# A change to a kernel

A Trainium2 kernel in Tile. Each change is traced through the code before it is run; then its result is given, and at the end why.

## The inputs

From the reference program:

~~~python
kernel_name = 'mk_seq_preln_d1_jaxref_r8_f338ad'
_drawn_inputs = setup_inputs
def setup_inputs(seed: int=0):
    np.random.seed(seed)
    _w = jnp.asarray
    def _L0_attn_setup():
        import jax, jax.numpy as jnp
        import numpy as np
        B, S, E, H, D = (4, 256, 128, 16, 64)
        def _large_negative_number(dtype):
            return jnp.asarray(-0.7 * jnp.finfo(dtype).max, dtype=dtype)
        key = jax.random.key(seed)
        k1, k2, k3 = jax.random.split(key, 3)
        x = jax.random.normal(k1, (B, S, E), dtype=jnp.float32)
        qkv_w = jax.random.normal(k2, (E, H, 3 * D), dtype=jnp.float32) * (1.0 / np.sqrt(E))
        qkv_b = jnp.zeros((H, 3 * D), dtype=jnp.float32)
        out_w = jax.random.normal(k3, (H, D, E), dtype=jnp.float32) * (1.0 / np.sqrt(H * D))
        out_b = jnp.zeros((E,), dtype=jnp.float32)
        return {'x': x, 'qkv_w': qkv_w, 'qkv_b': qkv_b, 'out_w': out_w, 'out_b': out_b}
    _L0_attn_in = _L0_attn_setup()
    def _L0_ffn_setup():
        import jax, jax.numpy as jnp
        import numpy as np
        TOP_K = 2
        def _ffn(x, gw, uw, dw):
            return jax.nn.silu(x @ gw.T) * (x @ uw.T) @ dw.T
        key = jax.random.key(seed)
        ks = jax.random.split(key, 8)
        w = lambda k, shape: jax.random.normal(k, shape, jnp.float32) * 0.02
        return dict(x=jax.random.normal(ks[0], (4, 256, 128), jnp.float32), gate_w=w(ks[1], (8, 128)), expert_gate=w(ks[2], (8, 352, 128)), expert_up=w(ks[3], (8, 352, 128)), expert_down=w(ks[4], (8, 128, 352)), shared_gate=w(ks[5], (352, 128)), shared_up=w(ks[6], (352, 128)), shared_down=w(ks[7], (128, 352)))
    _L0_ffn_in = _L0_ffn_setup()
    _d = {'L0_attn_x': _L0_attn_in['x'], 'L0_attn_qkv_w': _L0_attn_in['qkv_w'], 'L0_attn_qkv_b': _L0_attn_in['qkv_b'], 'L0_attn_out_w': _L0_attn_in['out_w'], 'L0_attn_out_b': _L0_attn_in['out_b'], 'L0_ffn_gate_w': _L0_ffn_in['gate_w'], 'L0_ffn_expert_gate': _L0_ffn_in['expert_gate'], 'L0_ffn_expert_up': _L0_ffn_in['expert_up'], 'L0_ffn_expert_down': _L0_ffn_in['expert_down'], 'L0_ffn_shared_gate': _L0_ffn_in['shared_gate'], 'L0_ffn_shared_up': _L0_ffn_in['shared_up'], 'L0_ffn_shared_down': _L0_ffn_in['shared_down']}
    _x0 = _d['L0_attn_x']
    _d['L0_attn_x'] = jax.random.normal(jax.random.fold_in(jax.random.key(seed), 1), (1, 2048, 128), dtype=_x0.dtype)
    del _x0
    return _d
def setup_inputs(seed=0):
    import zlib
    import numpy as np
    out = dict(_drawn_inputs(seed))
    spreads = {'L0_attn_qkv_b': (0.0, 0.1), 'L0_attn_out_b': (0.0, 0.1)}
    factors = {'L0_ffn_gate_w': 8.0,
     'L0_ffn_expert_gate': 8.0,
     'L0_ffn_expert_up': 8.0,
     'L0_ffn_expert_down': 8.0,
     'L0_ffn_shared_gate': 5.962,
     'L0_ffn_shared_up': 5.923,
     'L0_ffn_shared_down': 5.963}
    for name, (base, spread) in spreads.items():
        noise = np.random.default_rng([zlib.crc32(name.encode()), seed]).standard_normal(out[name].shape)
        drawn = base * np.exp(spread * noise) if base else spread * noise
        out[name] = jnp.asarray(drawn.astype(out[name].dtype))
    for name, factor in factors.items():
        out[name] = (out[name] * factor).astype(out[name].dtype)
    return out
~~~

## The kernel

This version passes the check below.

~~~python
from contextlib import ExitStack
import concourse.bass as bass
import concourse.tile as tile
from concourse import mybir
from concourse._compat import with_exitstack
from concourse.bass import ts
from concourse.masks import make_identity
F32 = mybir.dt.float32
F32R = mybir.dt.float32r
BF16 = mybir.dt.bfloat16
AF = mybir.ActivationFunctionType
ALU = mybir.AluOpType
AX = mybir.AxisListType
P = 128
W = 512
F32_MAX = 3.4028234663852886e38
MASKED = -0.7 * F32_MAX
LN_EPS = 1e-5
@with_exitstack
def attention_then_moe(
    ctx: ExitStack,
    tc: tile.TileContext,
    x: bass.AP,
    qkv_w: bass.AP,
    qk_b: bass.AP,
    v_b: bass.AP,
    out_w: bass.AP,
    out_b: bass.AP,
    gate_w: bass.AP,
    w_gate: bass.AP,
    w_up: bass.AP,
    w_down: bass.AP,
    out: bass.AP,
):
    nc = tc.nc
    _, S, E = x.shape
    _, _, H, D = qkv_w.shape
    F, NX, _ = w_down.shape
    NE = NX - 1
    NT = S // P
    NP = H // 2
    NG = S // W
    NB = W // P
    SCALE = 1.0 / D**0.5
    FCH = [(f0, min(P, F - f0)) for f0 in range(0, F, P)]
    NFC = len(FCH)
    x2 = x.rearrange("b (t p) e -> p (b t) e", p=P)
    out2 = out.rearrange("b (t p) e -> p (b t) e", p=P)
    const = ctx.enter_context(tc.tile_pool(name="const", bufs=1))
    small = ctx.enter_context(tc.tile_pool(name="small", bufs=3))
    norm = ctx.enter_context(tc.tile_pool(name="norm", bufs=2))
    xr = const.tile([P, NT, E], F32, name="xr")
    for g in range(NG):
        nc.sync.dma_start(xr[:, ts(g, NB), :], x2[:, ts(g, NB), :])
    wh = const.tile([E, 3, H, D], F32R, name="wh")
    wl = const.tile([E, 3, H, D], F32R, name="wl")
    bqk = const.tile([P, 2, NP], F32, name="bqk")
    wo = const.tile([P, NP, E], F32, name="wo")
    gwT = const.tile([E, NE], F32, name="gwT")
    bvT = const.tile([P, NP], F32, name="bvT")
    ob = const.tile([P, E], F32, name="ob")
    ident = const.tile([P, P], F32, name="ident")
    make_identity(nc, ident)
    ones = const.tile([P, D], F32, name="ones")
    nc.vector.memset(ones, 1.0)
    mask = const.tile([P, W], F32, name="mask")
    nc.gpsimd.memset(mask, 0.0)
    nc.gpsimd.affine_select(
        out=mask[:, W - P :],
        in_=mask[:, W - P :],
        compare_op=ALU.is_ge,
        fill=MASKED,
        base=0,
        pattern=[[-1, P]],
        channel_multiplier=1,
    )
    enum = const.tile([P, NB, NE], F32, name="enum")
    for e in range(NE):
        nc.gpsimd.memset(enum[:, :, e : e + 1], float(e - NE))
    comb = const.tile([P, NT, NE], F32, name="comb")
    psum = ctx.enter_context(tc.tile_pool(name="psum", bufs=2, space=bass.MemoryType.PSUM))
    def bank(name):
        return psum.tile([P, W], F32, tag="m", name=name)
    def layernorm(g, tag):
        stats = small.tile([P, NB, 6], F32, tag="stats", name=f"stats_{tag}{g}")
        mv = small.tile([P, NB, 2], F32, tag="mv", name=f"mv_{tag}{g}")
        for t in range(NB):
            nc.vector.bn_stats(stats[:, t, :], xr[:, NB * g + t, :])
        for t in range(NB):
            nc.vector.bn_aggr(mv[:, t, :], stats[:, t, :])
        ve = small.tile([P, NB], F32, tag="ve", name=f"ve_{tag}{g}")
        nc.vector.tensor_scalar_add(ve, mv[:, :, 1], LN_EPS)
        rstd = small.tile([P, NB], F32, tag="rstd", name=f"rstd_{tag}{g}")
        nc.scalar.activation(rstd, ve, AF.Ln)
        nc.scalar.activation(rstd, rstd, AF.Exp, scale=-0.5)
        fix = small.tile([P, NB], F32, tag="fix", name=f"fix_{tag}{g}")
        nc.vector.tensor_mul(fix, rstd, rstd)
        nc.vector.tensor_mul(fix, fix, ve)
        nc.vector.tensor_scalar(fix, fix, -0.5, 1.5, ALU.mult, ALU.add)
        nc.vector.tensor_mul(rstd, rstd, fix)
        xn = norm.tile([P, NB, E], F32, tag="xn", name=f"xn_{tag}{g}")
        for t in range(NB):
            nc.vector.tensor_scalar(
                xn[:, t, :],
                xr[:, NB * g + t, :],
                mv[:, t, 0:1],
                rstd[:, t : t + 1],
                ALU.subtract,
                ALU.mult,
            )
        return xn
    def transposed(g, xn, tag):
        pt = bank(f"pt_{tag}{g}")
        for t in range(NB):
            nc.tensor.transpose(pt[:, ts(t, P)], xn[:, t, :], ident)
        return pt
    def route(g, zT):
        def t8(tag):
            return small.tile([P, NB, NE], F32, tag=tag, name=f"{tag}_{g}")
        def t1(tag):
            return small.tile([P, NB], F32, tag=tag, name=f"{tag}_{g}")
        def wide(t):
            return t.unsqueeze(2).to_broadcast([P, NB, NE])
        pr = bank(f"pr_{g}")
        for t in range(NB):
            nc.tensor.matmul(
                pr[:, ts(t, NE)], zT[:, ts(NB * g + t, P)], gwT, start=True, stop=True
            )
        lg = t8("lg")
        nc.vector.tensor_copy(lg.rearrange("p t e -> p (t e)"), pr[:, : NB * NE])
        def first_best(logits, k):
            best = t1(f"best{k}")
            nc.vector.tensor_reduce(best, logits, AX.X, ALU.max)
            eq = t8(f"eq{k}")
            nc.vector.tensor_tensor(eq, logits, wide(best), ALU.is_equal)
            nc.vector.tensor_mul(eq, eq, enum)
            low = t1(f"low{k}")
            nc.vector.tensor_reduce(low, eq, AX.X, ALU.min)
            hot = t8(f"hot{k}")
            nc.vector.tensor_tensor(hot, enum, wide(low), ALU.is_equal)
            return best, hot
        best, hot1 = first_best(lg, 1)
        rest = t8("rest")
        nc.vector.scalar_tensor_tensor(rest, hot1, -0.9 * F32_MAX, lg, ALU.mult, ALU.add)
        _, hot2 = first_best(rest, 2)
        nc.vector.tensor_add(hot1, hot1, hot2)
        pe = t8("pe")
        nc.vector.tensor_sub(pe, lg, wide(best))
        nc.scalar.activation(pe, pe, AF.Exp)
        tot = t1("tot")
        nc.vector.tensor_reduce(tot, pe, AX.X, ALU.add)
        nc.vector.reciprocal(tot, tot)
        nc.vector.tensor_mul(pe, pe, wide(tot))
        nc.vector.tensor_mul(pe, pe, hot1)
        top = t1("top")
        nc.vector.tensor_reduce(top, pe, AX.X, ALU.add)
        nc.vector.tensor_scalar_add(top, top, 1e-20)
        nc.vector.reciprocal(top, top)
        nc.vector.tensor_mul(comb[:, ts(g, NB), :], pe, wide(top))
    at = ExitStack()
    pool = at.enter_context(tc.tile_pool(name="attn", bufs=2))
    psp = at.enter_context(tc.tile_pool(name="psp", bufs=2, space=bass.MemoryType.PSUM))
    once = at.enter_context(tc.tile_pool(name="once", bufs=1))
    HW_ = 4
    wqs = {}
    for h0 in range(0, H, HW_):
        wqs[h0] = pool.tile([E, 3, HW_, D], F32, tag="wq", name=f"wq_{h0}")
        nc.scalar.dma_start(wqs[h0], qkv_w[:, :, h0 : h0 + HW_, :])
        if h0 == 0:
            nc.scalar.dma_start(bqk, qk_b)
    nc.sync.dma_start(wo, out_w.rearrange("(j two) d e -> (two d) j e", two=2))
    nc.sync.dma_start(bvT, v_b)
    nc.sync.dma_start(ob, out_b.partition_broadcast(P))
    nc.sync.dma_start(gwT, gate_w)
    xh = once.tile([E, S], F32R, name="xh")
    xl = once.tile([E, S], F32R, name="xl")
    def split_w(h0, eng):
        hs = slice(h0, h0 + HW_)
        nc.scalar.copy(wh[:, :, hs, :], wqs[h0])
        eng.tensor_sub(wl[:, :, hs, :], wqs[h0], wh[:, :, hs, :].bitcast(F32))
    Q = 32
    negs = []
    for r in range(2):
        neg = once.tile([P, NB, Q + 1], F32, name=f"neg{r}")
        nc.vector.memset(neg, 0.0)
        negs.append(neg)
    NK = NG + 2
    kts = []
    for r in range(NK):
        kt = once.tile([P, 4, W], F32R, name=f"kt{r}")
        for sl in (1, 3):
            nc.scalar.activation(
                kt[D : D + 1, sl, :], mask[D : D + 1, :], AF.Exp, scale=0.0
            )
        kts.append(kt)
    steps = [(j, g) for j in range(NP) for g in range(NG)]
    qts, vts = {}, {}
    def kt_of(j, g):
        return kts[(j * NG + g) % NK]
    def qk_half(s, which):
        j, g = steps[s]
        pq = bank(f"pq_{s}_{which}")
        cols = ts(g, W)
        hs = slice(2 * j, 2 * j + 2)
        nc.tensor.matmul(pq, wh[:, which, hs, :], xh[:, cols], start=True, stop=False)
        nc.tensor.matmul(pq, wh[:, which, hs, :], xl[:, cols], start=False, stop=False)
        nc.tensor.matmul(pq, wl[:, which, hs, :], xh[:, cols], start=False, stop=True)
        b = bqk[:, which, j : j + 1]
        up, dn = slice(0, D), slice(D, 2 * D)
        act = nc.scalar.activation
        def low(dst, rows, hi):
            nc.vector.scalar_tensor_tensor(
                dst, pq[rows], b[rows], hi.bitcast(F32), ALU.add, ALU.subtract
            )
        if which == 0:
            qt = pool.tile([P, 4, W], F32R, tag="qt", name=f"qt_{s}", bufs=3)
            qts[s] = qt
            act(qt[up, 0, :], pq[up], AF.Identity, bias=b[up])
            act(qt[dn, 2, :], pq[dn], AF.Identity, bias=b[dn])
            low(qt[dn, 0, :], up, qt[up, 0, :])
            low(qt[up, 2, :], dn, qt[dn, 2, :])
            act(qt[up, 1, :], pq[up], AF.Identity, bias=b[up])
            act(qt[up, 3, :], pq[dn], AF.Identity, bias=b[dn])
        else:
            kt = kt_of(j, g)
            act(kt[up, 0, :], pq[up], AF.Identity, bias=b[up])
            act(kt[dn, 2, :], pq[dn], AF.Identity, bias=b[dn])
            low(kt[up, 1, :], up, kt[up, 0, :])
            low(kt[up, 3, :], dn, kt[dn, 2, :])
            act(kt[dn, 0, :], pq[up], AF.Identity, bias=b[up])
            act(kt[up, 2, :], pq[dn], AF.Identity, bias=b[dn])
    def v_half(quad, g, half):
        if half == 0:
            vts[quad, g] = pool.tile([P, NB, 4 * D], F32, tag="vt", name=f"vt_{quad}_{g}", bufs=6)
        vt = vts[quad, g]
        pv = bank(f"pv_{quad}_{g}_{half}").rearrange("p (t c) -> p t c", t=2)
        hs = slice(4 * quad, 4 * quad + 4)
        for t in range(2):
            tok = ts(NB * g + 2 * half + t, P)
            nc.tensor.matmul(pv[:, t, :], xh[:, tok], wh[:, 2, hs, :], start=True, stop=False)
            nc.tensor.matmul(pv[:, t, :], xh[:, tok], wl[:, 2, hs, :], start=False, stop=False)
            nc.tensor.matmul(pv[:, t, :], xl[:, tok], wh[:, 2, hs, :], start=False, stop=True)
        nc.scalar.copy(vt[:, 2 * half : 2 * half + 2, :], pv)
    mxs = {}
    def max_units(s):
        j, g = steps[s]
        def unit(b, c):
            if (b, c) == (0, 0):
                mxs[s] = small.tile([P, 2, NB, NG], F32, tag="mx", name=f"mx_{s}")
            mx = mxs[s]
            last = c == g
            cw = (b + 1) * P if last else W
            for h in range(2):
                rows = slice(h * D, (h + 1) * D)
                sc = psp.tile([P, W], F32, tag="sm", name=f"sm_{s}_{b}_{c}_{h}")
                nc.tensor.matmul(
                    sc[:, :cw],
                    qts[s][rows, 2 * h, ts(b, P)],
                    kt_of(j, c)[rows, 2 * h, :cw],
                    start=True,
                    stop=True,
                )
                m = mx[:, h, b, c : c + 1]
                if last:
                    junk = pool.tile([P, W], BF16, tag="junk", name=f"junk_{s}_{b}_{h}")
                    nc.vector.tensor_tensor_reduce(
                        out=junk[:, :cw],
                        in0=sc[:, :cw],
                        in1=mask[:, W - cw :],
                        scale=1.0,
                        scalar=-F32_MAX,
                        op0=ALU.add,
                        op1=ALU.max,
                        accum_out=m,
                    )
                else:
                    nc.vector.tensor_reduce(m, sc, AX.X, ALU.max)
        def done():
            neg = negs[s % 2]
            nc.vector.tensor_reduce(
                neg[:, :, 0 : Q + 1 : Q],
                mxs[s][:, :, :, : g + 1].rearrange("p h b c -> p b h c"),
                AX.X,
                ALU.max,
                negate=True,
            )
            pm = bank(f"pm_{s}")
            for b in range(NB):
                nc.tensor.transpose(pm[: Q + 1, ts(b, P)], neg[:, b, :], ident)
            for h in range(2):
                nc.scalar.copy(qts[s][D : D + 1, 2 * h + 1, :], pm[Q * h : Q * h + 1, :])
        return [lambda b=b, c=c: unit(b, c) for b in range(NB) for c in range(g + 1)], done
    accs, probs, avs = {}, {}, {}
    def order_of(g):
        return [NB * g + t for t in range(NB)] + list(range(NB * g))
    def scores(s, i):
        j, g = steps[s]
        kb = order_of(g)[i]
        q0 = max(0, kb - NB * g) * P
        kt, kc = kt_of(j, kb // NB), ts(kb % NB, P)
        qt = qts[s]
        p = pool.tile(
            [P, 2, W], F32, tag="acc" if i == 0 else "p", name=f"p_{s}_{i}", bufs=2 if i == 0 else 4
        )
        for h in range(2):
            st = psp.tile([P, W], F32, tag="st", name=f"st_{s}_{i}_{h}")
            nc.tensor.matmul(
                st[:, q0:], kt[:, 2 * h, kc], qt[:, 2 * h, q0:], start=True, stop=False
            )
            nc.tensor.matmul(
                st[:, q0:],
                kt[: D + 1, 2 * h + 1, kc],
                qt[: D + 1, 2 * h + 1, q0:],
                start=False,
                stop=True,
            )
            nc.scalar.activation(p[:, h, q0:], st[:, q0:], AF.Exp, scale=SCALE)
        if kb >= NB * g:
            d = p[:, :, q0 : q0 + P]
            nc.gpsimd.affine_select(
                out=d,
                in_=d,
                compare_op=ALU.is_ge,
                fill=0.0,
                base=0,
                pattern=[[0, 2], [1, P]],
                channel_multiplier=-1,
            )
        probs[s, i] = p
        if i == 0:
            accs[s] = p
    def times_v(s, i):
        j, g = steps[s]
        kb = order_of(g)[i]
        n = len(order_of(g))
        q0 = max(0, kb - NB * g) * P
        if i == 0:
            avs[s] = psp.tile([P, W], F32, tag="av", name=f"av_{s}")
        av, p = avs[s], probs.pop((s, i))
        vt = vts[j // 2, kb // NB]
        for h in range(2):
            c0 = ((j % 2) * 2 + h) * D
            nc.tensor.matmul(
                av[h * D : (h + 1) * D, q0:],
                vt[:, kb % NB, c0 : c0 + D],
                p[:, h, q0:],
                start=(i == 0),
                stop=(i == n - 1),
            )
        if i > 0:
            acc = accs[s]
            nc.gpsimd.tensor_add(acc[:, 0, q0:], acc[:, 0, q0:], p[:, 0, q0:])
            nc.vector.tensor_add(acc[:, 1, q0:], acc[:, 1, q0:], p[:, 1, q0:])
    def finish(s):
        j, g = steps[s]
        acc, av = accs.pop(s), avs.pop(s)
        bc = bank(f"bc_{s}")
        for h in range(2):
            nc.tensor.matmul(bc[h * D : (h + 1) * D, :], ones, acc[:, h, :], start=True, stop=True)
        r = pool.tile([P, W], F32, tag="r", name=f"r_{s}")
        nc.scalar.activation(r, bc, AF.Ln)
        nc.scalar.activation(r, r, AF.Exp, scale=-1.0)
        u = pool.tile([P, W], F32, tag="u", name=f"u_{s}", bufs=1)
        nc.vector.tensor_mul(u, bc, r)
        nc.vector.scalar_tensor_tensor(u, u, 2.0, r, ALU.subtract, ALU.mult)
        aT = pool.tile([P, W], F32, tag="aT", name=f"aT_{s}")
        nc.vector.scalar_tensor_tensor(aT, av, -1.0, u, ALU.mult, ALU.mult)
        return aT
    def project(s, aT):
        j, g = steps[s]
        po = bank(f"po_{s}")
        for b in range(NB):
            nc.tensor.matmul(po[:, ts(b, P)], aT[:, ts(b, P)], wo[:, j, :], start=True, stop=True)
        nc.vector.tensor_add(
            xr[:, ts(g, NB), :], xr[:, ts(g, NB), :], po.rearrange("p (b e) -> p b e", b=NB)
        )
    for g in range(NG):
        xn = layernorm(g, "a")
        if g == 0:
            split_w(0, nc.vector)
        pt = transposed(g, xn, "a")
        nc.scalar.copy(xh[:, ts(g, W)], pt)
        nc.vector.tensor_sub(xl[:, ts(g, W)], pt, xh[:, ts(g, W)].bitcast(F32))
        if g < 2:
            qk_half(g, 0)
            qk_half(g, 1)
            for half in range(2):
                v_half(0, g, half)
        if g == 0:
            units, done = max_units(0)
            for u in units:
                u()
            done()
    for h0 in range(HW_, H, HW_):
        split_w(h0, nc.gpsimd)
    pb = bank("pb")
    for j in range(NP):
        if j % 4 == 0:
            bvw = pool.tile([P, 4, P], F32, tag="r", name=f"bvw_{j}")
            nc.vector.tensor_copy(bvw, bvT[:, j : j + 4].unsqueeze(2).to_broadcast([P, 4, P]))
        nc.tensor.matmul(
            pb[:, :E], bvw[:, j % 4, :], wo[:, j, :], start=(j == 0), stop=(j == NP - 1)
        )
    nc.vector.tensor_add(ob, ob, pb[:, :E])
    for g in range(NG):
        nc.gpsimd.tensor_add(
            xr[:, ts(g, NB), :], xr[:, ts(g, NB), :], ob.unsqueeze(1).to_broadcast([P, NB, E])
        )
    slots = [(s, i) for s, (j, g) in enumerate(steps) for i in range(NB * (g + 1))]
    LAG = 2
    todo = {}
    def at_slot(t, f):
        todo.setdefault(t, []).append(f)
    first = {}
    for t, (s, i) in enumerate(slots):
        first.setdefault(s, t)
    for s, (j, g) in enumerate(steps):
        n = NB * (g + 1)
        t0 = first[s]
        if s + 1 < len(steps):
            units, done = max_units(s + 1)
            room = max(1, n - 1)
            for k, u in enumerate(units):
                at_slot(t0 + k * room // len(units), u)
            at_slot(t0 + room - 1, done)
        if s + 2 < len(steps):
            s2 = s + 2
            j2, g2 = steps[s2]
            at_slot(t0 + 0, lambda s2=s2: qk_half(s2, 0))
            at_slot(t0 + 1, lambda s2=s2: qk_half(s2, 1))
            if j2 % 2 == 0:
                at_slot(t0 + 2, lambda j2=j2, g2=g2: v_half(j2 // 2, g2, 0))
                at_slot(t0 + 3, lambda j2=j2, g2=g2: v_half(j2 // 2, g2, 1))
        held = []
        te = t0 + n - 1 + LAG
        at_slot(te + 1, lambda s=s, held=held: held.append(finish(s)))
        at_slot(te + 2, lambda s=s, held=held: project(s, held[0]))
    for t in range(len(slots) + LAG + 3):
        if t < len(slots):
            scores(*slots[t])
        for f in todo.get(t, []):
            f()
        if 0 <= t - LAG < len(slots):
            times_v(*slots[t - LAG])
    at.close()
    ffn = ctx.enter_context(tc.tile_pool(name="ffn", bufs=2))
    psf = ctx.enter_context(tc.tile_pool(name="psf", bufs=2, space=bass.MemoryType.PSUM))
    wst = ctx.enter_context(tc.tile_pool(name="wst", bufs=2))
    zT = ffn.tile([E, S], F32, name="zT", bufs=1)
    zh = ffn.tile([E, S], F32R, name="zh", bufs=1)
    zl = ffn.tile([E, S], F32R, name="zl", bufs=1)
    for g in range(NG):
        xn = layernorm(g, "m")
        pt = transposed(g, xn, "m")
        cols = ts(g, W)
        nc.scalar.copy(zT[:, cols], pt)
        nc.scalar.copy(zh[:, cols], pt)
        nc.vector.tensor_sub(zl[:, cols], pt, zh[:, cols].bitcast(F32))
        route(g, zT)
    def weights(e):
        raw = wst.tile([E, 2, F], F32, tag="raw", name=f"raw_{e}")
        nc.sync.dma_start(raw[:, 0, :], w_gate[:, e, :])
        nc.sync.dma_start(raw[:, 1, :], w_up[:, e, :])
        wd = wst.tile([P, NFC, E], F32, tag="wd", name=f"wd_{e}")
        for c, (f0, fn) in enumerate(FCH):
            nc.sync.dma_start(wd[:fn, c, :], w_down[f0 : f0 + fn, e, :])
        eh = wst.tile([E, 2, F], F32R, tag="eh", name=f"eh_{e}")
        el = wst.tile([E, 2, F], F32R, tag="el", name=f"el_{e}")
        nc.gpsimd.tensor_copy(eh, raw)
        nc.gpsimd.tensor_sub(el, raw, eh.bitcast(F32))
        return eh, el, wd
    def hidden(g, e, eh, el):
        h = ffn.tile([P, NFC, W], F32, tag="h", name=f"h_{g}_{e}")
        cols = ts(g, W)
        for c, (f0, fn) in enumerate(FCH):
            pgu = []
            for k in range(2):
                pk = psf.tile([P, W], F32, tag=f"pgu{k}", name=f"pgu{k}_{g}_{e}_{c}")
                wgh, wgl = eh[:, k, f0 : f0 + fn], el[:, k, f0 : f0 + fn]
                nc.tensor.matmul(pk[:fn], wgh, zh[:, cols], start=True, stop=False)
                nc.tensor.matmul(pk[:fn], wgh, zl[:, cols], start=False, stop=False)
                nc.tensor.matmul(pk[:fn], wgl, zh[:, cols], start=False, stop=True)
                pgu.append(pk)
            sg = ffn.tile([P, W], F32, tag="sg", name=f"sg_{g}_{e}_{c}", bufs=3)
            nc.scalar.activation(sg[:fn], pgu[0][:fn], AF.Silu)
            nc.vector.tensor_mul(h[:fn, c, :], sg[:fn], pgu[1][:fn])
        return h
    def down(g, e, h, wd):
        py = psf.tile([P, NB, E], F32, tag="py", name=f"py_{g}_{e}")
        for t in range(NB):
            for c, (f0, fn) in enumerate(FCH):
                nc.tensor.matmul(
                    py[:, t, :],
                    h[:fn, c, ts(t, P)],
                    wd[:fn, c, :],
                    start=(c == 0),
                    stop=(c == NFC - 1),
                )
        if e == NE:
            nc.vector.tensor_add(xr[:, ts(g, NB), :], xr[:, ts(g, NB), :], py)
        else:
            for t in range(NB):
                b = NB * g + t
                nc.vector.scalar_tensor_tensor(
                    xr[:, b, :], py[:, t, :], comb[:, b, e : e + 1], xr[:, b, :], ALU.mult, ALU.add
                )
    experts = [NE, *range(NE)]
    order = [(e, g) for e in experts for g in range(NG)]
    held = None
    ws = {experts[0]: weights(experts[0])}
    for n, (e, g) in enumerate([*order, (None, None)]):
        now = None
        if e is not None:
            if g == 0:
                k = experts.index(e)
                if k + 1 < NX:
                    ws[experts[k + 1]] = weights(experts[k + 1])
            eh, el, wd = ws[e]
            now = (g, e, hidden(g, e, eh, el), wd)
        if held is not None:
            down(*held)
            if held[1] == experts[-1]:
                hg = held[0]
                nc.sync.dma_start(out2[:, ts(hg, NB), :], xr[:, ts(hg, NB), :])
        held = now
def _laid_out(a):
    import numpy as _np
    E, H, D3 = a["L0_attn_qkv_w"].shape
    D = D3 // 3
    b = a["L0_attn_qkv_b"].reshape(H // 2, 2, 3, D)
    def with_shared(experts, shared):
        return _np.concatenate([a[experts], a[shared][None]])
    return {
        "x": a["L0_attn_x"],
        "qkv_w": a["L0_attn_qkv_w"].reshape(E, H, 3, D).transpose(0, 2, 1, 3),
        "qk_b": b[:, :, :2].transpose(1, 3, 2, 0).reshape(2 * D, 2, H // 2),
        "v_b": b[:, :, 2].transpose(1, 2, 0).reshape(2 * D, H // 2),
        "out_w": a["L0_attn_out_w"],
        "out_b": a["L0_attn_out_b"],
        "gate_w": a["L0_ffn_gate_w"].transpose(1, 0),
        "w_gate": with_shared("L0_ffn_expert_gate", "L0_ffn_shared_gate").transpose(2, 0, 1),
        "w_up": with_shared("L0_ffn_expert_up", "L0_ffn_shared_up").transpose(2, 0, 1),
        "w_down": with_shared("L0_ffn_expert_down", "L0_ffn_shared_down").transpose(2, 0, 1),
    }
_OUTS = [((1, 2048, 128), "float32")]
def kernel(**inputs):
    import numpy as _np
    import concourse.bacc as _bacc
    import concourse.tile as _tile
    from concourse import mybir as _mybir
    from concourse.bass_utils import run_bass_kernel_spmd as _run
    nc = _bacc.Bacc("TRN2", target_bir_lowering=False, num_devices=1)
    arrays, args = {}, []
    for name, a in _laid_out({k: _np.asarray(v) for k, v in inputs.items()}).items():
        a = _np.ascontiguousarray(a)
        arrays[f"in_{name}_dram"] = a
        args.append(
            nc.dram_tensor(
                f"in_{name}_dram", a.shape, _mybir.dt.from_np(a.dtype), kind="ExternalInput"
            ).ap()
        )
    for i, (shape, dtype) in enumerate(_OUTS):
        dt = _mybir.dt.from_np(_np.dtype(dtype))
        args.append(nc.dram_tensor(f"out_{i}_dram", shape, dt, kind="ExternalOutput").ap())
    with _tile.TileContext(nc, schedule_with_timeline_sim=True) as tc:
        attention_then_moe(tc, *args)
    r = _run(nc, [arrays], core_ids=[0])
    got = tuple(r.results[0][f"out_{i}_dram"] for i in range(len(_OUTS)))
    return got[0]
~~~

## The check

Each version is built for the chip and then run in the instruction-level simulator with its race detector on. The run must end, and the outputs must be finite and agree with the reference within bounds. A version can fail by a data race, a semaphore race, a deadlock, NaN or inf, wrong values, a read of memory that it has not written, or a refusal by the build. The simulator fills memory that was never written with NaN and refuses most reads of bytes that still belong to an earlier tile. Tile gives a tile its slot at its first write; tiles of one tag take their slots in the order in which the code first writes them, while other ready work may be reordered; a deadlock over slots is found when the kernel is built.

## Change 1, to the kernel above

~~~diff
--- before.py
+++ after.py
@@ -59,6 +59,7 @@
     gwT = const.tile([E, NE], F32, name="gwT")
     bvT = const.tile([P, NP], F32, name="bvT")
     ob = const.tile([P, E], F32, name="ob")
+    nc.scalar.preload_act_table_set("natural_log_exp_and_others")
     ident = const.tile([P, P], F32, name="ident")
     make_identity(nc, ident)
     ones = const.tile([P, D], F32, name="ones")
@@ -562,7 +563,7 @@
     for i, (shape, dtype) in enumerate(_OUTS):
         dt = _mybir.dt.from_np(_np.dtype(dtype))
         args.append(nc.dram_tensor(f"out_{i}_dram", shape, dt, kind="ExternalOutput").ap())
-    with _tile.TileContext(nc, schedule_with_timeline_sim=True) as tc:
+    with _tile.TileContext(nc) as tc:
         attention_then_moe(tc, *args)
     r = _run(nc, [arrays], core_ids=[0])
     got = tuple(r.results[0][f"out_{i}_dram"] for i in range(len(_OUTS)))
~~~

### Trace

1. Hunks in order.
 - Hunk 1 adds `nc.scalar.preload_act_table_set("natural_log_exp_and_others")` after the `ob` declaration and before `ident`. It names no tile, pool tag, PSUM bank, semaphore, shape or index, and sits on the ScalarE stream.
 - Hunk 2 changes `_tile.TileContext(nc, schedule_with_timeline_sim=True)` to `_tile.TileContext(nc)`. It touches no buffer directly, only how ready instructions are ordered.

2. Operands of the added call. It has one argument, a set name. The Trainium skill, "ScalarE: Activation LUTs", lists this exact name as the set holding both exp and ln. The spelling agrees character for character. There is no SBUF or PSUM operand, so no dtype, alignment or partition rule applies, and no byte is read before it is written. How the builder implements the method is not printed.

3. Neighbours of the call on ScalarE. Before it, the printed code issues only `nc.sync.dma_start(xr...)` for g = 0..3, on another queue. After it come `nc.scalar.dma_start(wqs[h0], ...)` and `nc.scalar.dma_start(bqk, qk_b)`, then `nc.scalar.activation(kt[D : D + 1, sl, :], mask[D : D + 1, :], AF.Exp, scale=0.0)`. The load changes only the active tables, so the DMAs are unaffected, and the Exp finds its function in the set.

4. Can a later function miss the active set? Kernel functions are Ln, Exp, Identity, copy and Silu. In `layernorm`, `AF.Ln` then `AF.Exp` use the preloaded set. Identity and copy are fillers in every set by the same page. Silu in `hidden` is not named in this set. That page says a back-end pass puts a load before every activation needing one, so an explicit first load does not pin the set. If the scheduler interleaves `route`'s Exp with the first `hidden`'s Silu, the cost is extra loads rather than wrong tables, provided loads are placed after ordering; that placement code is not printed. Before the change, the same functions already required switches.

5. Could the call be hoisted or sunk by the scheduler? It has no tile dependency. Placed late, it would at worst switch the set in front of a Silu; whether load placement accounts for an explicit load is on an unseen line. It is early in program order and ready at once, so it should precede the first activation. Nothing printed pushes it past thousands of later instructions.

6. Hunk 2: do data orders survive? Dependencies are recorded per tile access before ordering, and semaphores are assigned after it. `xr` is written in `project` (`nc.vector.tensor_add`), by the gpsimd bias add, and read in `layernorm(g, "m")`; all are tracked accesses. The static `negs` and `kts` tiles carry write-after-read edges too. For s = 0, `kt_of(0,0)` is kts[0]; with NG = 4 and NK = 6, step 6 (j=1, g=2) reuses kts[0]. Its `qk_half(6, 1)` is queued at first[4]+1, after all of j=0's scores (steps 0 to 3) have been written in the code. Any ordering must keep those reads first.

7. Slot waits under another ordering. Tag "m" has 2 banks, "sm", "st" and "av" 2 each: 8 banks, the full 16 KiB per partition. In `qk_half` one `pq` is consumed by its own copies; in `done` one `pm`; in `finish` one `bc`; each is released without needing a third "m" tile. For "acc", bufs=2: step s's tile lives until `finish(s)`, issued at te+1, three slots after its last `scores`. Step s+1 has taken the second slot by then. The shortest step, g=0, has n=4, so step s+2 is first written at least four slots after step s ends, past te+1 = n-1+3. The order is met.

8. Tag "qt", bufs=3: `qk_half(s+2, 0)` at first[s] is preceded by `scores(s, 0)`. Live are s, s+1, s+2. At that point s-1's last `scores` is already written at the preceding slot, so its slot frees. Tag "p", bufs=4, with LAG 2: at most three live. Tag "vt", bufs=6: quad 1 tiles for g=0,1 take the fifth and sixth slots, and g=2 is queued at first[8]+2, after quad 0's g=0 tile is last used by `times_v` of step 7 at slot first[8]+1. That read precedes it in code. None of these counts depends on the timeline option.

9. FFN pools open after `at.close()`. "m" 2, "pgu0" 2, "pgu1" 2, "py" 2 again total 8 banks; reuse of attention's banks depends on releases, which Tile tracks. In the weights, `raw`, `wd`, `eh` and `el` have 2 slots: `weights(experts[k+1])` at g=0 is written before `down` of (experts[k-1], g=3). Is that a cycle? The new `wd` needs the old `wd` released, which waits on that `down`, issued later in the code. The new `wd` is a DMA on sync, while `down` waits on `h`, matmuls and vector work. Sync holds no instruction these need ahead of the blocked one, and `eh`/`el` of experts[k-1] were last read in `hidden`, already written. So it closes unless the ordering must follow the code strictly, which the scheduler does not: other ready work may be reordered.

10. Space: neither hunk adds a tile, so SBUF and PSUM totals are unchanged. Arithmetic is unchanged too; the same accumulation chains with `start`/`stop` sit in their own banks.

11. Weighing. No certain fault is found. The riskiest place is the preload against Silu, closed by the back-end load before each activation that needs one; second is the `wd` slot wait under the other ordering, closed by the lack of anything on the sync queue that `down` needs. The forecast is a pass with unchanged results.

Verdict before the run: it passes the check (chance of passing: 88 in 100).

### Result

The version passed the check.

## Why change 1 passed

A near version deadlocked:

~~~text
DeadlockException: Deadlock detected!
Tile wq_8_115 (needed by I-116, InstDMACopy from kernel.py::168) is waiting for a slot of tag 'wq' of pool 'attn' (bufs=2); all of that tag's slots are held by wq_0_110, wq_4_113.
If the tiles on a line above must be live at the same time, raise bufs= for their tag or give some of them another tag.
  line 565, in kernel: with _tile.TileContext(nc, linearize=True) as tc:
~~~

From that version to this one:

~~~diff
--- before.py
+++ after.py
@@ -60,4 +60,5 @@
     bvT = const.tile([P, NP], F32, name="bvT")
     ob = const.tile([P, E], F32, name="ob")
+    nc.scalar.preload_act_table_set("natural_log_exp_and_others")
     ident = const.tile([P, P], F32, name="ident")
     make_identity(nc, ident)
@@ -563,5 +564,5 @@
         dt = _mybir.dt.from_np(_np.dtype(dtype))
         args.append(nc.dram_tensor(f"out_{i}_dram", shape, dt, kind="ExternalOutput").ap())
-    with _tile.TileContext(nc, linearize=True) as tc:
+    with _tile.TileContext(nc) as tc:
         attention_then_moe(tc, *args)
     r = _run(nc, [arrays], core_ids=[0])
~~~

The place most easily broken is tag `wq`, with two slots for four tiles. The loop `for h0 in range(0, H, HW_)` writes `wqs[0]`, `wqs[4]`, `wqs[8]` and `wqs[12]` by `nc.scalar.dma_start(wqs[h0], ...)` before any `split_w` is written. `wq_8` needs the slot of `wq_0` or of `wq_4`; in code order the first to be released is that of `wq_0`, only after the copy and subtraction of `split_w(0, nc.vector)`, later in the code. `wq_12` likewise waits for `split_w(4, nc.gpsimd)`.

The near version kept code order with `linearize=True`. Its message names `wq_8_115` waiting while `wq_0_110` and `wq_4_113` hold both slots, which is this cycle. The line `with _tile.TileContext(nc) as tc:` lets ready work, including the ScalarE copy of `split_w(0)`, go ahead of the waiting DMA. The passing kernel, with `schedule_with_timeline_sim=True`, was not linearized either, and that protected the same lines there.

The deciding rule is the check's statement that other ready work may be reordered, together with the message. The preload touches no tile. A needed table load is placed before each activation by the back end, as the Trainium skill says in "ScalarE: Activation LUTs".

The trace in hindsight. The pass was forecast, but the tightest slot wait was missed. Step 3 quotes the `wqs` DMAs without counting four tiles against two slots. Step 9 decided by the right rule, on `wd`: "other ready work may be reordered".

Step 8 is false at "last used by `times_v` of step 7 at slot first[8]+1". `order_of(3)` puts blocks 0 to 3 at i = 4 to 7, so the last use is at first[7]+9. The slot at first[8]+1 reads block 11, in the g=2 tile. The order it defends still holds.

Step 10 is false where it says that the accumulation chains "sit in their own banks". One `av` bank holds the chains of both heads, on different partitions, and one `pv` or `py` bank holds several chains on different columns. Neither hunk changes this, so its conclusion stands.

Steps 4 and 5 rest on unprinted preload and load-placement code. The result shows that the preload builds and runs in the simulator; a run on the chip is not run. It settles the `wd` wait of step 9.

To carry over. When a change alters `TileContext` ordering options, count the tiles of each tag written before their first release, and check whether any slot wait needs instructions that stand later in the code.
